# Two attention layers with context cross-attention and top-two expert routing

A Trainium2 kernel in raw Bass, and a series of changes to it. Each change is traced through the code, then its result is given.

The kernel takes 8 sequences of 56 tokens as four tiles of 112 tokens through two layers of self-attention, cross-attention over 1500 context keys and two mixtures of 8 experts. Each engine runs its own instruction stream: SP loads weights and context, Pool builds constants and splits keys, PE multiplies into the eight banks of `PS`, ACT applies functions, and DVE does normalisation, gating and the accumulation into `tc_`. Batches and experts run in `Fori` loops, in most of which two steps use the two halves `par` of double buffers. Counting semaphores written by hand order the engines: a producer increments on completion, a consumer waits for a count. On DVE the helper `seq` makes the engine wait for its own instruction through `dve_step`.

## The inputs

The reference program's inputs, by name, type and shape:

~~~text
x: float32 [8, 56, 128]
ctx_512: float32 [8, 1500, 64]
L0_xattn_ln1_g: float32 [128]
L0_xattn_ln1_b: float32 [128]
L0_xattn_ln2_g: float32 [128]
L0_xattn_ln2_b: float32 [128]
L0_xattn_a1_wq: float32 [16, 128, 32]
L0_xattn_a1_wk: float32 [16, 128, 32]
L0_xattn_a1_wv: float32 [16, 128, 32]
L0_xattn_a1_li1_w: float32 [512, 128]
L0_xattn_a1_li1_b: float32 [128]
L0_xattn_a1_lnx_g: float32 [128]
L0_xattn_a1_lnx_b: float32 [128]
L0_xattn_a1_lny_g: float32 [128]
L0_xattn_a1_lny_b: float32 [128]
L0_xattn_a1_ln3_g: float32 [128]
L0_xattn_a1_ln3_b: float32 [128]
L0_xattn_a1_li2_w: float32 [128, 512]
L0_xattn_a1_li2_b: float32 [512]
L0_xattn_a1_li3_w: float32 [512, 128]
L0_xattn_a1_li3_b: float32 [128]
L0_xattn_a2_wq: float32 [16, 128, 32]
L0_xattn_a2_wk: float32 [16, 64, 32]
L0_xattn_a2_wv: float32 [16, 64, 32]
L0_xattn_a2_li1_w: float32 [512, 128]
L0_xattn_a2_li1_b: float32 [128]
L0_xattn_a2_lnx_g: float32 [128]
L0_xattn_a2_lnx_b: float32 [128]
L0_xattn_a2_lny_g: float32 [64]
L0_xattn_a2_lny_b: float32 [64]
L0_xattn_a2_ln3_g: float32 [128]
L0_xattn_a2_ln3_b: float32 [128]
L0_xattn_a2_li2_w: float32 [128, 512]
L0_xattn_a2_li2_b: float32 [512]
L0_xattn_a2_li3_w: float32 [512, 128]
L0_xattn_a2_li3_b: float32 [128]
L0_ffn_ln1_g: float32 [128]
L0_ffn_ln1_b: float32 [128]
L0_ffn_attn_w: float32 [128, 128]
L0_ffn_ln2_g: float32 [128]
L0_ffn_ln2_b: float32 [128]
L0_ffn_gate_w: float32 [8, 128]
L0_ffn_gate_proj: float32 [8, 512, 128]
L0_ffn_up_proj: float32 [8, 512, 128]
L0_ffn_down_proj: float32 [8, 128, 512]
L1_xattn_Wq: float32 [128, 1024]
L1_xattn_Wk: float32 [64, 1024]
L1_xattn_Wv: float32 [64, 1024]
L1_xattn_Wo: float32 [1024, 128]
L1_xattn_bo: float32 [128]
L1_ffn_Wq: float32 [16, 128, 8]
L1_ffn_Wk: float32 [16, 128, 8]
L1_ffn_Wv: float32 [16, 128, 8]
L1_ffn_gate_W: float32 [128, 8]
L1_ffn_W1: float32 [8, 128, 512]
L1_ffn_b1: float32 [8, 512]
L1_ffn_W2: float32 [8, 512, 128]
L1_ffn_b2: float32 [8, 128]
L1_ffn_ln1_g: float32 [128]
L1_ffn_ln1_b: float32 [128]
L1_ffn_ln2_g: float32 [128]
L1_ffn_ln2_b: float32 [128]
~~~

## The kernel

This version passes the check below. Parts that the changes do not touch are left out, as marked.

~~~python
import concourse.bass as bass
import concourse.mybir as mybir
from contextlib import ExitStack
BATCH, SEQ, C = 8, 56, 128
KEYS, CTX = 1500, 64
HEADS = 16
TILES = 4
TP = BATCH * SEQ // TILES
TOK = BATCH * SEQ
KT = 12
KP = KEYS // KT
HQ = HEADS * SEQ
HQ_TILES = HQ // 128
HALF = HQ // 2
FF = 512
FCH = FF // 128
EXPERTS = 8
EPS = 1e-5
NEG = -1e30
SPAN = 500
SPANS = KEYS // SPAN
ROWS = ["L0_xattn_ln1_g", "L0_xattn_ln1_b", "L0_xattn_a1_li1_b", "L0_xattn_a1_li3_b",
        "L0_xattn_ln2_g", "L0_xattn_ln2_b", "L0_xattn_a2_li1_b", "L0_xattn_a2_li3_b",
        "L1_xattn_bo", "L1_ffn_ln1_g", "L1_ffn_ln1_b", "L1_ffn_ln2_g", "L1_ffn_ln2_b"]
COLS = ["L0_xattn_a1_lnx_g", "L0_xattn_a1_lnx_b", "L0_xattn_a1_lny_g", "L0_xattn_a1_lny_b",
# ... lines 26 to 32 left out
NCOLS = COL_B1 + EXPERTS * FCH
class Count:
    def __init__(self):
        self.n = 0
    def up(self, k=1):
        self.n += k
        return self.n
def build_program(nc, d, out):
    f32, f32r, i32 = mybir.dt.float32, mybir.dt.float32r, mybir.dt.int32
    ALU, ACT, AX = mybir.AluOpType, mybir.ActivationFunctionType, mybir.AxisListType
    with ExitStack() as ctx:
        def sb(name, shape, dt=f32):
            return ctx.enter_context(nc.sbuf_tensor(name, shape, dt))
        def sem(name):
            return ctx.enter_context(nc.semaphore(name))
        PS = ctx.enter_context(nc.psum_tensor("PS", [128, 8, 512], f32))
# ... lines 49 to 91 left out
        CT = sb("CT", [KP, KT, CTX])
# ... lines 93 to 102 left out
        def part(off, n):
            return arena[:, off:off + n]
        XX = part(0, KT * 128).rearrange("p (k n) -> p k n", k=KT)[0:KP]
        Y = part(1536, KEYS)
        V = part(3072, 2 * KT * 128).rearrange("p (b k n) -> p b k n", b=2, k=KT)[0:KP]
        P = part(6144, 3 * HQ).rearrange("p (b n) -> p b n", b=3)[0:KP]
        S = part(0, 2 * 16 * TP).rearrange("p (b h k) -> p b h k", b=2, h=16)[0:TP]
        Kblk = part(3584, 16 * TP).rearrange("p (c h k) -> p c h k", c=4, h=4)
        PT = part(5376, 2 * 4 * TP).rearrange("p (b h q) -> p b h q", b=2, h=4)[0:TP]
        VT = part(6272, TILES * 512).rearrange("p (t n) -> p t n", t=TILES)[0:TP]
        OT = part(8320, 2 * 512).rearrange("p (b n) -> p b n", b=2)[0:TP]
# ... lines 114 to 192 left out
        def row(name, t=TILES):
            v = rows[:, ROWS.index(name):ROWS.index(name) + 1, :]
            return v.broadcast_to([TP, t, C])
        def col(name):
            return cols[:, COLS.index(name):COLS.index(name) + 1]
        def static_and_loop(engine, step, last):
            step(0, 0, True)
            with engine.Fori(0, (last - 1) // 2) as i:
                step(2 * i + 1, 1, True)
                step(2 * i + 2, 0, True)
            step(last, last % 2, False)
        @block.sync
        def _(sp):
            sp.dma_start(x_in[:, :, :], d["x"].rearrange("(t p) c -> p t c", p=TP)).then_inc(x_loaded, 16)
            sp.dma_start(rows[:, :, :], d["rows"].partition_broadcast(TP)).then_inc(params_loaded, 16)
            sp.dma_start(cols[:, :], d["cols"]).then_inc(params_loaded, 16)
# ... lines 209 to 223 left out
            def load_pads(call, D, wk, wv):
                per = 128 // D
                sp.wait_ge(pads_zeroed, 2 * (call + 1))
                for r in range(per):
                    src = wk[r:HEADS:per].rearrange("g d c -> d g c")
# ... lines 229 to 235 left out
            def load_ct(n, par, has_next):
                sp.wait_ge(xx_ready, n + 1)
                sp.dma_start(CT[:, :, :], d["ctx"][bass.ds(n + 1, 1)].rearrange("b (p k) c -> p (b k) c", p=KP)) \
                    .then_inc(ct_loaded, 16)
            sp.dma_start(CT[:, :, :], d["ctx"][0:1].rearrange("b (p k) c -> p (b k) c", p=KP)).then_inc(ct_loaded, 16)
            with sp.Fori(0, BATCH - 1) as i:
                load_ct(i, 0, True)
            sp.wait_ge(proj_ps, 2)
            sp.dma_start(w_qL1, d["L1_Wq"]).then_inc(wL1_loaded, 16)
# ... lines 245 to 247 left out
            def load_expert0(e, par):
                for j, name in enumerate(("gp", "up", "dp")):
                    sp.dma_start(we[:, par, j * 512:(j + 1) * 512], d[name][bass.ds(e, 1)].rearrange("a p n -> (a p) n")) \
                        .then_inc(expert_loaded[par], 16)
            def load_expert1(e, par):
                for j, name in enumerate(("W1", "W2")):
                    sp.dma_start(we[:, par, j * 512:(j + 1) * 512], d[name][bass.ds(e, 1)].rearrange("a p n -> (a p) n")) \
                        .then_inc(expert_loaded[par], 16)
            def load_experts(call, load):
                load(0, 0)
                load(1, 1)
                with sp.Fori(0, EXPERTS // 2 - 1) as i:
                    for par in range(2):
                        sp.wait_ge(dn_ps, 2 * i + EXPERTS * call + par + 1)
                        load(2 * i + 2 + par, par)
            load_experts(0, load_expert0)
            load_pads(1, 64, d["L1_Wk"], d["L1_Wv"])
            def load_kv(n, par, first):
                g = n + BATCH
                sp.wait_ge(kab_ready, g)
                for j in range(2):
                    sp.dma_start(Y[j * CTX:(j + 1) * CTX, :], d["ctxT"][bass.ds(n, 1)].rearrange("a c k -> (a c) k")) \
                        .then_inc(y_loaded, 16)
                sp.wait_ge(pv_done, (g - 1) * KT)
                sp.dma_start(V[:, par, :, 0:CTX], d["ctx"][bass.ds(n, 1)].rearrange("b (p k) c -> p (b k) c", p=KP)) \
                    .then_inc(v_loaded[par], 16)
            sp.wait_ge(dn_ps, EXPERTS)
            with sp.Fori(0, BATCH // 2) as i:
                load_kv(2 * i, 0, True)
                load_kv(2 * i + 1, 1, True)
            load_experts(1, load_expert1)
            sp.wait_ge(tm_ready, 10)
            sp.dma_start(out.rearrange("(t p) c -> p t c", p=TP), x_in[:, :, :]).then_inc(out_stored, 16)
            sp.wait_ge(out_stored, 16)
        @block.gpsimd
        def _(pool):
            n = Count()
            def seq(ins):
                ins.then_inc(consts_step, 1)
                pool.wait_ge(consts_step, n.up())
            def zero_pads(call):
                pool.memset(wkpad[:, :, :], 0.0).then_inc(pads_zeroed, 1)
                pool.wait_ge(pads_zeroed, 2 * call + 1)
                pool.memset(wvpad[:, :, :], 0.0).then_inc(pads_zeroed, 1)
                pool.wait_ge(pads_zeroed, 2 * call + 2)
            seq(pool.memset(ones[:, :], 1.0))
            seq(pool.memset(ident[:, :], 0.0))
            seq(pool.affine_select(out=ident[:, :], in_=ident[:, :], compare_op=ALU.not_equal, fill=1.0,
                                   base=0, pattern=[[-1, 128]], channel_multiplier=1))
            seq(pool.memset(mask_blocks[:, :], 0.0))
            seq(pool.affine_select(out=mask_blocks[:, 0:SEQ], in_=mask_blocks[:, 0:SEQ], compare_op=ALU.is_ge,
                                   fill=NEG, base=SEQ - 1, pattern=[[0, SEQ]], channel_multiplier=-1))
            seq(pool.affine_select(out=mask_blocks[:, SEQ:TP], in_=mask_blocks[:, SEQ:TP], compare_op=ALU.is_ge,
                                   fill=NEG, base=-SEQ, pattern=[[0, SEQ]], channel_multiplier=1))
            seq(pool.memset(mask_later[:, :], 1.0))
            seq(pool.affine_select(out=mask_later[:, :], in_=mask_later[:, :], compare_op=ALU.is_gt, fill=0.0,
                                   base=0, pattern=[[1, TP]], channel_multiplier=-1))
            seq(pool.affine_select(out=mask_causal[:, :], in_=mask_blocks[:, :], compare_op=ALU.is_ge, fill=NEG,
                                   base=0, pattern=[[-1, TP]], channel_multiplier=1))
            for m, w, k in ((heads4, 32, 4), (heads16, 8, 16)):
                seq(pool.memset(m[:, :], 1.0))
                seq(pool.affine_select(out=m[:, :], in_=m[:, :], compare_op=ALU.is_ge, fill=0.0,
                                       base=0, pattern=[[-w, k]], channel_multiplier=1))
                seq(pool.affine_select(out=m[:, :], in_=m[:, :], compare_op=ALU.is_ge, fill=0.0,
                                       base=w - 1, pattern=[[w, k]], channel_multiplier=-1))
            zero_pads(0)
            seq(pool.memset(kB[64:128, :, :].bitcast(f32), 0.0))
            seq(pool.memset(kB[64:66, :, :].bitcast(f32), 1.0))
            seq(pool.memset(qB[64:128, :, :].bitcast(f32), 0.0))
            def self_attention(call, heads, chunk_of):
                pool.wait_ge(lin_moved, 12 if call == 0 else LIN_U1 + 8 + 3)
                for p in range(TILES):
                    for c in range(4):
                        if p >= 1:
                            pool.wait_ge(s_ps, 16 * call + 4 * (p - 1) + c + 1)
                        k = big2[:, chunk_of(c), p * TP:(p + 1) * TP].unsqueeze(1).broadcast_to([128, 4, TP])
                        m = heads[:, :] if call == 0 else heads[:, 4 * c:4 * c + 4]
                        pool.tensor_tensor(Kblk[:, c, :, :], k, m.unsqueeze(2).broadcast_to([128, 4, TP]), ALU.mult) \
                            .then_inc(kblk_ready, 1)
                    if call == 0 and p >= 1:
                        mask_pair(p - 1)
                if call == 0:
                    mask_pair(TILES - 1)
            def mask_pair(p):
                pool.wait_ge(sum_done, p + 1)
                pool.tensor_tensor(S[:, p % 2], S[:, p % 2], mask_later[:, :].unsqueeze(1).broadcast_to([TP, 16, TP]),
                                   ALU.mult).then_inc(masked, 1)
            self_attention(0, heads4, lambda c: c)
            def normalise(nb):
                pool.wait_ge(xxT_ps, SPANS * nb) if not isinstance(nb, int) or nb > 0 else None
                pool.wait_ge(ct_loaded, 16 * nb + 16)
                mean = cmean[:, bass.ds(nb * KT, KT)].unsqueeze(2).broadcast_to([KP, KT, CTX])
                rstd = crstd[:, bass.ds(nb * KT, KT)]
                pool.tensor_tensor(CT[:, :, :], CT[:, :, :], mean, ALU.subtract).then_inc(consts_step, 1)
                pool.wait_ge(consts_step, 2 * nb + (n.n + 1))
                for j in range(2):
                    ins = pool.tensor_tensor(XX[:, :, j * CTX:(j + 1) * CTX], CT[:, :, :],
                                             rstd.unsqueeze(2).broadcast_to([KP, KT, CTX]), ALU.mult)
                ins.then_inc(xx_ready, 1)
                pool.memset(gsp[:, :], 0.0).then_inc(consts_step, 1)
            def split_keys(g, par, src_sem, src_val):
                pool.wait_ge(src_sem, src_val)
                pool.tensor_tensor(kA[:, par, :], Y[:, :], ones[:, :].broadcast_to([128, KEYS]), ALU.mult) \
                    .then_inc(kstep, 1)
                pool.wait_ge(kstep, 2 * g + 1)
                pool.tensor_tensor(kA[64:128, par, :], Y[64:128, :], kA[64:128, par, :], ALU.subtract) \
                    .then_inc(kstep, 1)
                pool.wait_ge(kstep, 2 * g + 2)
                pool.tensor_tensor(kB[0:64, par, :], kA[0:64, par, :], ones[0:64, :].broadcast_to([64, KEYS]), ALU.mult) \
                    .then_inc(kab_ready, 1)
            def prep0(nb, par, has_next):
                if not isinstance(nb, int) or nb >= 2:
                    pool.wait_ge(pv_done, KT * (nb - 1))
                split_keys(nb, par, y_ready, SPANS * nb + SPANS)
                pool.tensor_copy(V[:, par, :, 0:CTX], XX[:, :, 0:CTX]).then_inc(v_ready, 1)
                if has_next:
                    pool.wait_ge(v_ready, nb + 1)
                    normalise(nb + 1)
            gsp = sb("gsp", [1, 1])
            kstep = sem("kstep")
            pool.wait_ge(stats_ready, 1)
            pool.wait_ge(proj_ps, 1)
            pool.memset(V[:, :, :, CTX:128], 1.0)
            normalise(0)
            prep0(0, 0, True)
            with pool.Fori(0, (BATCH - 2) // 2) as i:
                prep0(2 * i + 1, 1, True)
                prep0(2 * i + 2, 0, True)
            prep0(BATCH - 1, 1, False)
            n.up(2 * BATCH)
            pool.wait_ge(lin_ps, LIN_U0 + 4)
            zero_pads(1)
            def prep1(nb, par):
                g = nb + BATCH
                pool.wait_ge(pv_done, KT * (g - 1))
                split_keys(g, par, y_loaded, 32 * nb + 32)
            pool.wait_ge(dn_ps, EXPERTS)
            pool.memset(V[:, :, :, CTX:128], 1.0).then_inc(v_ready, 1)
            with pool.Fori(0, BATCH // 2) as i:
                prep1(2 * i, 0)
                prep1(2 * i + 1, 1)
            self_attention(1, heads16, lambda c: 0)
        @block.scalar
        def _(sc):
            fmT, lin, pts = Count(), Count(), Count()
            def move_fm(outs):
                sc.wait_ge(fmT_ps, fmT.up())
                for dst, g, b in outs:
                    if g is None:
                        ins = sc.activation(dst, PS[:, 7, 0:TOK], ACT.Identity)
                    else:
                        ins = sc.activation(dst, PS[:, 7, 0:TOK], ACT.Identity, bias=col(b), scale=col(g))
                ins.then_inc(fm_ready, 1)
            def move_lin(dst, n, func=ACT.Identity, bias=0.0, parts=128, view=None):
                sc.wait_ge(lin_ps, lin.up())
                src = PS[0:parts, (lin.n - 1) % 7, 0:n]
                sc.activation(dst, view(src) if view else src, func, bias=bias).then_inc(lin_moved, 1)
            def self_attention(call):
                def exp(p):
                    sc.wait_ge(s_shifted, TILES * call + p + 1)
                    sc.activation(S[:, p % 2], S[:, p % 2], ACT.Exp).then_inc(exp_done, 1)
# ... lines 409 to 423 left out
            def mlp(pre, c0):
                move_fm([(xn[:, :], pre + "ln3_g", pre + "ln3_b")])
                for c in range(FCH):
                    move_lin(big2[:, c, :], TOK, ACT.Gelu, cols[:, c0 + c:c0 + c + 1])
            def queries(nq):
                for c in range(nq):
                    move_lin(big1[:, c, :], TOK)
                for h in range(HEADS):
                    move_lin(qp[:, :, h, :], TOK, view=lambda s: s.rearrange("p (b q) -> p b q", b=BATCH))
            def cross(call, scale):
                def fills(nb):
                    for f in range(SPANS):
                        sc.wait_ge(xxT_ps, SPANS * nb + f + 1)
                        sc.activation(Y[:, f * SPAN:(f + 1) * SPAN], PS[:, f % 2, 0:SPAN], ACT.Identity,
                                      bias=col("L0_xattn_a2_lny_b"), scale=col("L0_xattn_a2_lny_g")) \
                            .then_inc(y_ready, 1)
                def step(b, par, has_next):
                    g0 = (b + BATCH * call) * KT
                    for kt in range(KT):
                        sc.wait_ge(st_ps, g0 + kt + 1)
                        if call or not isinstance(b, int) or b or kt >= 3:
                            sc.wait_ge(pv_done, g0 + kt - 2)
                        bank = 2 + 2 * (kt % 2)
                        sc.activation(P[:, kt % 3, :].rearrange("p (j n) -> p j n", j=2),
                                      PS[0:KP, bank:bank + 2, 0:HALF], ACT.Exp, scale=scale).then_inc(p_ready, 1)
                        if kt == 1 and has_next and call == 0:
                            sc.wait_ge(kab_ready, b + 1)
                            fills(b + 1)
                if call == 0:
# ... lines 453 to 472 left out
            def gate(call):
                sc.wait_ge(gate_in, call + 1)
                sc.activation(gt[:, 0], gt[:, 0], ACT.Exp).then_inc(gate_exp, 1)
# ... lines 476 to 478 left out
            def silu(e, par, has_next):
                for c in range(FCH):
                    m = e * FCH + c
                    sc.wait_ge(g_ps, m + 1)
                    if not isinstance(e, int) or m >= 2:
                        sc.wait_ge(mul_done, m - 1)
                    sc.activation(sg[:, c % 2, :], PS[:, 2 + c % 2, 0:TOK], ACT.Silu).then_inc(g_moved, 1)
# ... lines 486 to 498 left out
            def relu(e, par, has_next):
                for c in range(FCH):
                    m = e * FCH + c
                    sc.wait_ge(g_ps, m + 1 + EXPERTS * FCH)
                    if not isinstance(e, int) or e >= 2:
                        sc.wait_ge(dn_ps, e - 1 + EXPERTS)
                    sc.activation(act[:, par, c, :], PS[:, 2 + c % 2, 0:TOK], ACT.Relu,
                                  bias=cols[:, bass.ds(COL_B1 + m, 1)]).then_inc(g_moved, 1)
            static_and_loop(sc, relu, EXPERTS - 1)
        @block.vector
        def _(v):
            n, proj = Count(), Count()
            def seq(ins):
                ins.then_inc(dve_step, 1)
                v.wait_ge(dve_step, n.up())
            def rsqrt(y, var, tmp):
                seq(v.tensor_scalar(y.bitcast(i32), var.bitcast(i32), -0.5, 1597463007.0, ALU.mult, ALU.add))
                for _ in range(4):
                    seq(v.tensor_tensor(tmp, y, y, ALU.mult))
                    seq(v.scalar_tensor_tensor(tmp, tmp, -0.5, var, ALU.mult, ALU.mult))
                    seq(v.scalar_tensor_tensor(y, tmp, 1.5, y, ALU.add, ALU.mult))
            def layernorm(src, dst):
                for t in range(TILES):
                    ins = v.bn_stats(stats[:, t, :], src[:, t, :])
                seq(ins)
                for t in range(TILES):
                    ins = v.bn_aggr(mv[:, t, :], stats[:, t, :])
                seq(ins)
                seq(v.tensor_scalar(rs[:, 0, :], mv[:, :, 1], EPS, None, ALU.add))
                rsqrt(rs[:, 1, :], rs[:, 0, :], rs[:, 2, :])
                for t in range(TILES):
                    ins = v.tensor_scalar(dst[:, t, :], src[:, t, :], mv[:, t, 0:1], rs[:, 1, t:t + 1],
                                          ALU.subtract, ALU.mult)
                seq(ins)
            def tt(dst, a, b, op):
                seq(v.tensor_tensor(dst, a, b, op))
            def affine(dst, src, g, b):
                tt(dst, src, row(g), ALU.mult)
                tt(dst, dst, row(b), ALU.add)
            def proj_in():
                v.wait_ge(proj_ps, proj.up())
                return PS[0:TP, 0, :].rearrange("p (t c) -> p t c", t=TILES)
            def ready():
                v.engine_nop().then_inc(tm_ready, 1)
            def self_attention(call, scale, mask, D):
# ... lines 544 to 560 left out
                def sums(p):
                    v.wait_ge(exp_done, TILES * call + p + 1)
                    v.tensor_reduce(rsum[:, p % 2, :], S[:, p % 2], AX.X, ALU.add).then_inc(sum_done, 1)
                    v.wait_ge(sum_done, TILES * call + p + 1)
                    seq(v.reciprocal(rsum[:, p % 2, :], rsum[:, p % 2, :]))
                def output(p):
# ... lines 567 to 570 left out
                    v.tensor_tensor(dst.rearrange("p (h e) -> p h e", e=D),
                                    PS[0:TP, 6, 0:16 * D].rearrange("p (h e) -> p h e", e=D),
                                    rsum[:, p % 2, :].unsqueeze(2).broadcast_to([TP, 16, D]),
                                    ALU.mult).then_inc(o_sa_ready, 1)
                shift(0)
                for p in range(TILES):
# ... lines 577 to 580 left out
            def mlp(b1, b3, skip):
                tt(tb[:, :, :], proj_in(), tb[:, :, :], ALU.add)
                layernorm(tb, hat)
                ready()
                tt(tc_[:, :, :], tb[:, :, :], row(b3), ALU.add)
                tt(tc_[:, :, :], tc_[:, :, :], skip[:, :, :], ALU.add)
                tt(tc_[:, :, :], proj_in(), tc_[:, :, :], ALU.add)
            def cross(call):
                def split_queries(nb, par):
                    if call or not isinstance(nb, int) or nb >= 2:
                        v.wait_ge(pv_done, KT * (nb + BATCH * call - 1))
                    q = qp[:, bass.ds(nb, 1)].rearrange("p a h q -> p (a h q)")
                    v.tensor_copy(qA[:, par, :], q).then_inc(qs_ready, 1)
                    v.wait_ge(qs_ready, 2 * (nb + BATCH * call) + 1)
                    v.tensor_tensor(qB[0:64, par, :], q[0:64], qA[0:64, par, :], ALU.subtract).then_inc(qs_ready, 1)
                def maxima(nb, par):
# ... lines 597 to 601 left out
                    v.wait_ge(sc_max, (g + 1) * HQ_TILES * SPANS)
                    v.tensor_reduce(negm[:, :], mx[:, :, :], AX.X, ALU.max, negate=True).then_inc(negm_ready, 1)
                    v.wait_ge(negm_ready, 4 * g + 1)
                    v.tensor_copy(mhr[:, :], negm[:, :]).then_inc(negm_ready, 1)
# ... lines 606 to 612 left out
                def output(b):
# ... lines 614 to 618 left out
                    v.tensor_tensor(qp[0:64, bass.ds(b, 1)].rearrange("p a h q -> p (a h q)")
                                    .rearrange("p (j n) -> p j n", j=2),
                                    PS[0:64, 6:8, 0:HALF], rden[:, :].rearrange("p (j n) -> p j n", j=2),
                                    ALU.mult).then_inc(o_moved, 1)
                def step(b, par, has_next):
                    if has_next:
                        split_queries(b + 1, 1 - par)
                        maxima(b + 1, 1 - par)
                    output(b)
# ... lines 628 to 632 left out
            def gate(call):
                src = proj_in()
                seq(v.tensor_copy(lg[:, :, :], PS[0:TP, 0, 0:TILES * EXPERTS].rearrange("p (t e) -> p t e", t=TILES)))
                for t in range(TILES):
                    ins = v.max(top[:, t, :], lg[:, t, :])
                seq(ins)
                bc = lambda a: a.broadcast_to([TP, TILES, EXPERTS])
                v.tensor_tensor(gt[:, 0], lg[:, :, :], bc(top[:, :, 0:1]), ALU.subtract).then_inc(gate_in, 1)
                tt(gt[:, 1], lg[:, :, :], bc(top[:, :, 1:2]), ALU.is_gt)
                tt(gt[:, 2], lg[:, :, :], bc(top[:, :, 1:2]), ALU.is_equal)
                seq(v.tensor_reduce(gs[:, :], gt[:, 1], AX.X, ALU.add))
                tt(gt[:, 3, :, 0], gt[:, 2, :, 0], gs[:, :], ALU.add)
                for e in range(1, EXPERTS):
                    tt(gt[:, 3, :, e], gt[:, 3, :, e - 1], gt[:, 2, :, e], ALU.add)
                seq(v.scalar_tensor_tensor(gt[:, 2], gt[:, 3], 2.0, gt[:, 2], ALU.is_le, ALU.mult))
                tt(gt[:, 1], gt[:, 1], gt[:, 2], ALU.add)
                v.wait_ge(gate_exp, call + 1)
                tt(gt[:, 1], gt[:, 1], gt[:, 0], ALU.mult)
                seq(v.tensor_reduce(gs[:, :], gt[:, 1], AX.X, ALU.add))
                seq(v.reciprocal(gs[:, :], gs[:, :]))
                seq(v.tensor_tensor(comb[:, :, :].rearrange("p e t -> p t e"), gt[:, 1],
                                    gs[:, :].unsqueeze(2).broadcast_to([TP, TILES, EXPERTS]), ALU.mult))
                v.engine_nop().then_inc(comb_ready, 1)
            def add_expert(e, par, call):
                g = e + EXPERTS * call
                v.tensor_copy(cw[:, par, :], comb[:, bass.ds(e, 1), :].rearrange("p a t -> p (a t)")) \
                    .then_inc(cw_ready, 1)
                v.wait_ge(cw_ready, g + 1)
                v.wait_ge(dn_ps, g + 1)
                if call or not isinstance(e, int) or e:
                    v.wait_ge(dn_added, g)
                for t in range(TILES):
                    ins = v.scalar_tensor_tensor(tc_[:, t, :], PS[0:TP, 4 + par, t * C:(t + 1) * C],
                                                 cw[:, par, t:t + 1], tc_[:, t, :], ALU.mult, ALU.add)
                ins.then_inc(dn_added, 1)
            cw_ready = sem("cw_ready")
            o_step = sem("o_step")
            v.wait_ge(x_loaded, 16)
            layernorm(x_in, hat)
            layernorm(hat, hat)
            v.wait_ge(params_loaded, 32)
            affine(ta[:, :, :], hat[:, :, :], "L0_xattn_ln1_g", "L0_xattn_ln1_b")
            layernorm(ta, hat)
            ready()
            tt(tb[:, :, :], ta[:, :, :], row("L0_xattn_a1_li1_b"), ALU.add)
            v.wait_ge(craw_loaded, 16)
            for b in range(BATCH):
# ... lines 680 to 682 left out
                w = slice(b * KT, (b + 1) * KT)
                tt(cmean[:, w], cst[:, :, 1], cst[:, :, 4], ALU.add)
                tt(ctmp[:, 0, w], cst[:, :, 1], cst[:, :, 4], ALU.subtract)
                tt(ctmp[:, 1, w], cst[:, :, 2], cst[:, :, 5], ALU.add)
            seq(v.tensor_scalar(cmean[:, :], cmean[:, :], 0.5, None, ALU.mult))
            seq(v.tensor_scalar(ctmp[:, 0, :], ctmp[:, 0, :], 0.5, None, ALU.mult))
            tt(ctmp[:, 0, :], ctmp[:, 0, :], ctmp[:, 0, :], ALU.mult)
            seq(v.scalar_tensor_tensor(ctmp[:, 0, :], ctmp[:, 1, :], 1.0 / CTX, ctmp[:, 0, :], ALU.mult, ALU.add))
            seq(v.tensor_scalar(ctmp[:, 0, :], ctmp[:, 0, :], EPS, None, ALU.add))
            rsqrt(crstd[:, :], ctmp[:, 0, :], ctmp[:, 1, :])
            v.engine_nop().then_inc(stats_ready, 1)
            self_attention(0, 32 ** -0.5, mask_blocks, 32)
            mlp("L0_xattn_a1_li1_b", "L0_xattn_a1_li3_b", ta)
            layernorm(tc_, hat)
            affine(ta[:, :, :], hat[:, :, :], "L0_xattn_ln2_g", "L0_xattn_ln2_b")
            layernorm(ta, hat)
            ready()
            tt(tb[:, :, :], ta[:, :, :], row("L0_xattn_a2_li1_b"), ALU.add)
            cross(0)
            seq(v.tensor_scalar(qp[0:64, :, :, :].rearrange("p b h q -> p (b h q)"),
                                qp[0:64, :, :, :].rearrange("p b h q -> p (b h q)"),
                                col("L0_xattn_a2_lny_g")[0:64], col("L0_xattn_a2_lny_b")[0:64],
                                ALU.mult, ALU.add))
            v.engine_nop().then_inc(u_ready, 1)
            mlp("L0_xattn_a2_li1_b", "L0_xattn_a2_li3_b", ta)
            tt(x_in[:, :, :], x_in[:, :, :], tc_[:, :, :], ALU.add)
            layernorm(x_in, ta)
            layernorm(ta, hat)
            ready()
            tt(tb[:, :, :], proj_in(), ta[:, :, :], ALU.add)
            layernorm(tb, hat)
            ready()
            tt(tc_[:, :, :], x_in[:, :, :], tb[:, :, :], ALU.add)
            gate(0)
            def expert0(e, par, has_next):
                for c in range(FCH):
                    m = e * FCH + c
                    v.wait_ge(g_moved, m + 1)
                    if not isinstance(e, int) or e >= 2:
                        v.wait_ge(dn_ps, e - 1)
                    v.tensor_tensor(act[:, par, c, :], sg[:, c % 2, :], PS[:, 6 + c % 2, 0:TOK], ALU.mult) \
                        .then_inc(mul_done, 1)
                if not isinstance(e, int) or e:
                    add_expert(e - 1, 1 - par, 0)
            static_and_loop(v, expert0, EXPERTS - 1)
            add_expert(EXPERTS - 1, 1, 0)
            v.wait_ge(dn_added, EXPERTS)
            layernorm(tc_, hat)
            ready()
            tt(x_in[:, :, :], tc_[:, :, :], row("L1_xattn_bo"), ALU.add)
            cross(1)
            v.engine_nop().then_inc(u_ready, 1)
            tt(x_in[:, :, :], proj_in(), x_in[:, :, :], ALU.add)
            layernorm(x_in, ta)
            ready()
            self_attention(1, 128 ** -0.5, mask_causal, 8)
            v.wait_ge(o_sa_ready, 2 * TILES)
            layernorm(tb, hat)
            affine(tb[:, :, :], hat[:, :, :], "L1_ffn_ln1_g", "L1_ffn_ln1_b")
            tt(tb[:, :, :], tb[:, :, :], ta[:, :, :], ALU.add)
            ready()
            tt(x_in[:, :, :], x_in[:, :, :], tb[:, :, :], ALU.add)
            gate(1)
            v.wait_ge(combT_ps, 1)
            seq(v.tensor_copy(combT[:, :], PS[0:EXPERTS, 7, 0:TOK]))
            v.engine_nop().then_inc(combT_ready, 1)
            seq(v.tensor_copy(tc_[:, :, :], proj_in()))
            def expert1(e, par, has_next):
                if not isinstance(e, int) or e:
                    add_expert(e - 1, 1 - par, 1)
            static_and_loop(v, expert1, EXPERTS - 1)
            add_expert(EXPERTS - 1, 1, 1)
            v.wait_ge(dn_added, 2 * EXPERTS)
            layernorm(tc_, hat)
            affine(hat[:, :, :], hat[:, :, :], "L1_ffn_ln2_g", "L1_ffn_ln2_b")
            tt(x_in[:, :, :], x_in[:, :, :], hat[:, :, :], ALU.add)
            ready()
        @block.tensor
        def _(pe):
            tm, fm, lin, pts = Count(), Count(), Count(), Count()
            def to_fm(src):
                pe.wait_ge(tm_ready, tm.up())
                for t in range(TILES):
                    ins = pe.transpose(PS[:, 7, t * TP:(t + 1) * TP], src[:, t, :], ident[0:TP, 0:TP])
                ins.then_inc(fmT_ps, 1)
            def linear(products, nout, parts=128, offs=None):
                j = lin.n
                if j >= 7:
                    pe.wait_ge(lin_moved, j - 6)
                for i, (l, r) in enumerate(products):
# ... lines 773 to 775 left out
                    else:
                        ins = pe.matmul(PS[0:parts, j % 7, i * nout:(i + 1) * nout], l, r, start=True, stop=True)
                lin.up()
                ins.then_inc(lin_ps, 1)
            def project(lhs, w, chunks, width=C):
                for t in range(TILES):
                    for c in range(chunks):
                        ins = pe.matmul(PS[0:TP, 0, t * width:(t + 1) * width], lhs(c, t), w(c),
                                        start=c == 0, stop=c == chunks - 1)
                ins.then_inc(proj_ps, 1)
            def tok(tile, t):
                return tile[:, t * TP:(t + 1) * TP]
            def self_attention(call, q, D):
                last = lin.n
                pe.wait_ge(lin_moved, last)
                def scores(p):
                    for c in range(4):
                        pe.wait_ge(kblk_ready, 16 * call + 4 * p + c + 1)
                        if p >= 1:
                            pe.wait_ge(s_read, 16 * call + 4 * (p - 1) + c + 1)
                        pe.matmul(PS[0:TP, c, 0:4 * TP], q(c, p), Kblk[:, c, :, :].rearrange("p h k -> p (h k)"),
                                  start=True, stop=True).then_inc(s_ps, 1)
                def values(p):
                    if call == 0:
# ... lines 800 to 804 left out
                    def transposes(c):
                        if p * 4 + c >= 2:
                            pe.wait_ge(pt_moved, 16 * call + 4 * p + c - 1)
                        for h in range(4):
                            ins = pe.transpose(PS[0:TP, 4 + c % 2, h * TP:(h + 1) * TP], S[:, p % 2, 4 * c + h, :],
                                               ident[0:TP, 0:TP])
                        ins.then_inc(pt_ps, 1)
                    def weigh(c):
                        pe.wait_ge(pt_moved, 16 * call + 4 * p + c + 1)
                        for h in range(4):
                            hh = 4 * c + h
                            ins = pe.matmul(PS[0:TP, 6, hh * D:(hh + 1) * D], PT[:, c % 2, h, :],
                                            VT[:, p, hh * D:(hh + 1) * D], start=True, stop=True)
                        return ins
                    transposes(0)
# ... lines 820 to 824 left out
                def out_t(p):
                    pe.wait_ge(o_sa_ready, p + 1)
                    if p >= 1:
                        pe.wait_ge(oT_moved, p)
                    for c in range(4):
                        ins = pe.transpose(PS[:, 7, c * TP:(c + 1) * TP], OT[:, p % 2, c * 128:(c + 1) * 128],
                                           ident[0:TP, 0:TP])
                    ins.then_inc(oT_ps, 1)
# ... lines 833 to 839 left out
            def mlp(w):
                project(lambda c, t: tok(big1[:, c, :], t), lambda c: w[0][:, c * C:(c + 1) * C], 4)
                to_fm(hat)
                pe.wait_ge(fm_ready, fm.up())
                for c in range(FCH):
                    linear([(w[1][:, c * 128:(c + 1) * 128], xn[:, :])], TOK)
                pe.wait_ge(lin_moved, lin.n)
                project(lambda c, t: tok(big2[:, c, :], t), lambda c: w[2][:, c * C:(c + 1) * C], FCH)
            def queries(wq, nq, loaded, per):
                pe.wait_ge(fm_ready, fm.up())
                for c in range(nq):
                    linear([(wq[:, c * 128:(c + 1) * 128], xn[:, :])], TOK)
                pe.wait_ge(pads_loaded, loaded)
                pe.wait_ge(lin_moved, lin.n)
                for h in range(HEADS):
                    linear([(wkpad[:, h, :], big1[:, h // per, :])], TOK)
            def cross(call):
# ... lines 857 to 867 left out
                def score(nb, par, j):
                    g = nb + BATCH * call
                    if j == 0:
                        pe.wait_ge(kab_ready, g + 1)
                        pe.wait_ge(qs_ready, 2 * g + 2)
                        if call or not isinstance(nb, int) or nb >= 1:
# ... lines 874 to 877 left out
                    pe.matmul(PS[:, j % 2, 0:SPAN], qA[:, par, r * 128:(r + 1) * 128],
                              kA[:, par, s * SPAN:(s + 1) * SPAN], start=True, stop=True).then_inc(sc_ps, 1)
                def max_rows(nb):
                    g = nb + BATCH * call
                    pe.wait_ge(negm_ready, 4 * g + 4)
                    for j in range(HQ_TILES):
                        ins = pe.matmul(PS[64:66, j // 4, (j % 4) * 128:(j % 4 + 1) * 128], mhl[:, j, :], ident[:, :],
                                        start=True, stop=True)
                    ins.then_inc(mrow_ps, 1)
                def score_t(b, par, kt):
# ... lines 888 to 893 left out
                    for j in range(2):
                        bank = PS[0:KP, 2 + 2 * (kt % 2) + j, 0:HALF]
                        pe.matmul(bank, kA[:, par, keys], qA[:, par, j * HALF:(j + 1) * HALF], start=True, stop=False)
                        ins = pe.matmul(bank, kB[:, par, keys], qB[:, par, j * HALF:(j + 1) * HALF],
                                        start=False, stop=True)
                    ins.then_inc(st_ps, 1)
                def weigh(b, par, kt):
                    g0 = KT * (b + BATCH * call)
                    if kt == 0:
                        if call == 0:
                            pe.wait_ge(v_ready, b + 1)
                        else:
                            pe.wait_ge(v_loaded[par], (b - par) * 8 + 16)
                        if call or not isinstance(b, int) or b:
                            pe.wait_ge(o_moved, b + BATCH * call)
                    pe.wait_ge(p_ready, g0 + kt + 1)
# ... lines 910 to 940 left out
            def outputs(call, nq, per):
                pe.wait_ge(u_ready, call + 1)
                for c in range(nq):
                    linear([(wvpad[:, h, :], qp[:, :, h, :]) for h in range(c * per, (c + 1) * per)], TOK)
                pe.wait_ge(lin_moved, lin.n)
            def moe(call, gate_w):
# ... lines 947 to 951 left out
                def up(e, par, has_next):
                    pe.wait_ge(expert_loaded[par], (e - par) * (loads * 8) + (before + loads * 16))
                    for c in range(FCH):
                        m = e * FCH + c
                        if isinstance(m, int) and m < 2:
                            pass
                        elif call == 0:
                            pe.wait_ge(mul_done, m - 1)
                        else:
                            pe.wait_ge(g_moved, m - 1 + EXPERTS * FCH)
                        mm = pe.matmul(PS[:, 2 + c % 2, 0:TOK], w[:, par, 0, c * 128:(c + 1) * 128], xn[:, :],
                                       start=True, stop=True)
                        if call == 0:
                            mm = pe.matmul(PS[:, 6 + c % 2, 0:TOK], w[:, par, 1, c * 128:(c + 1) * 128], xn[:, :],
                                           start=True, stop=True)
                        mm.then_inc(g_ps, 1)
                def down(e, par):
                    if call == 0:
                        pe.wait_ge(mul_done, (e + 1) * FCH)
                    else:
                        pe.wait_ge(g_moved, (e + 1 + EXPERTS) * FCH)
                    if not isinstance(e, int) or e >= 2:
                        pe.wait_ge(dn_added, e + EXPERTS * call)
                    for t in range(TILES):
                        for c in range(FCH):
                            mm = pe.matmul(PS[0:TP, 4 + par, t * C:(t + 1) * C], tok(act[:, par, c, :], t),
                                           w[:, par, 2 - call, c * C:(c + 1) * C], start=c == 0, stop=c == FCH - 1)
                    mm.then_inc(dn_ps, 1)
                def step(e, par, has_next):
                    up(e, par, has_next)
                    if not isinstance(e, int) or e:
                        down(e - 1, 1 - par)
                    if call == 1 and isinstance(e, int) and e == 0:
                        pe.wait_ge(comb_ready, 2)
                        for t in range(TILES):
                            mm = pe.transpose(PS[0:EXPERTS, 7, t * TP:(t + 1) * TP], comb[:, :, t],
                                              ident[0:TP, 0:TP])
                        mm.then_inc(combT_ps, 1)
                        pe.wait_ge(combT_ready, 1)
                        project(lambda c, t: combT[:, t * TP:(t + 1) * TP], lambda c: b2[:, :], 1)
                static_and_loop(pe, step, EXPERTS - 1)
                down(EXPERTS - 1, 1)
            pe.wait_ge(consts_step, 18)
            to_fm(hat)
            pe.wait_ge(fm_ready, fm.up())
            pe.wait_ge(wA_loaded, 6 * 16)
            for c in range(4):
                linear([(w_q1[:, c * 128:(c + 1) * 128], xn[:, :])], TOK)
            for c in range(4):
                linear([(w_k1[:, c * 128:(c + 1) * 128], yn[:, :])], TOK)
            for p in range(TILES):
                linear([(tok(yn, p), w_v1)], 512, TP)
            self_attention(0, lambda c, p: tok(big1[:, c, :], p), 32)
            pe.wait_ge(oT_moved, TILES)
            mlp(w_a1)
            to_fm(hat)
            pe.wait_ge(wB_loaded, 8 * 16)
            queries(wq2, 4, 12 * 16, 4)
# ... lines 1010 to 1026 left out
            linear([(w_qkvL1[:, 1, :], xn[:, :])], TOK)
            linear([(tok(xn, p), w_qkvL1[:, 2, :]) for p in range(TILES)], C, TP, offs=True)
            self_attention(1, lambda c, p: tok(big1[:, 0, :], p), 8)
            to_fm(tb)
            moe(1, gate1)
def kernel(**inputs):
    import numpy as np
    import concourse.bacc as bacc
    from concourse.bass_utils import run_bass_kernel_spmd
    a = {k: np.asarray(v) for k, v in inputs.items()}
# ... lines 1037 to 1041 left out
    arrays = {
        "x": a["x"].reshape(TOK, C),
        "ctx": ctx,
        "ctxT": ctx.reshape(BATCH, KP, KT, CTX).transpose(0, 3, 2, 1).reshape(BATCH, CTX, KEYS),
        "rows": np.stack([a[n] for n in ROWS]),
        "cols": np.concatenate([np.stack([both(a[n]) for n in COLS], axis=1),
# ... lines 1048 to 1069 left out
    d = {k: nc.dram_tensor("in_" + k, v.shape, f32, kind="ExternalInput").ap() for k, v in arrays.items()}
    out = nc.dram_tensor("out", (TOK, C), f32, kind="ExternalOutput").ap()
# ... lines 1072 to 1075 left out
~~~

## The check

Each version is built for the chip and then run in the instruction-level simulator with its race detector on. The run must end, and the outputs must be finite and agree with the reference within bounds. A version can fail by a data race (a PSUM bank conflict among them), a semaphore race, a deadlock, NaN or inf, wrong values, a read of memory that it has not written, or a refusal by the build. The simulator fills memory that was never written with NaN and refuses most reads of bytes that still belong to an earlier tile.

## Change 1, to the kernel above

~~~diff
--- before.py
+++ after.py
@@ -370,9 +370,11 @@
             pool.memset(V[:, :, :, CTX:128], 1.0)
             normalise(0)
             prep0(0, 0, True)
-            with pool.Fori(0, (BATCH - 2) // 2) as i:
-                prep0(2 * i + 1, 1, True)
+            prep0(1, 1, True)
+            with pool.Fori(0, BATCH // 2 - 2) as i:
                 prep0(2 * i + 2, 0, True)
+                prep0(2 * i + 3, 1, True)
+            prep0(BATCH - 2, 0, True)
             prep0(BATCH - 1, 1, False)
             n.up(2 * BATCH)
             pool.wait_ge(lin_ps, LIN_U0 + 4)
@@ -659,8 +661,7 @@
                     .then_inc(cw_ready, 1)
                 v.wait_ge(cw_ready, g + 1)
                 v.wait_ge(dn_ps, g + 1)
-                if call or not isinstance(e, int) or e:
-                    v.wait_ge(dn_added, g)
+                v.wait_ge(dn_added, g + call + 1)
                 for t in range(TILES):
                     ins = v.scalar_tensor_tensor(tc_[:, t, :], PS[0:TP, 4 + par, t * C:(t + 1) * C],
                                                  cw[:, par, t:t + 1], tc_[:, t, :], ALU.mult, ALU.add)
@@ -712,21 +713,19 @@
             tt(tb[:, :, :], proj_in(), ta[:, :, :], ALU.add)
             layernorm(tb, hat)
             ready()
-            tt(tc_[:, :, :], x_in[:, :, :], tb[:, :, :], ALU.add)
+            v.tensor_tensor(tc_[:, :, :], x_in[:, :, :], tb[:, :, :], ALU.add).then_inc(dn_added, 1)
             gate(0)
             def expert0(e, par, has_next):
                 for c in range(FCH):
                     m = e * FCH + c
                     v.wait_ge(g_moved, m + 1)
-                    if not isinstance(e, int) or e >= 2:
-                        v.wait_ge(dn_ps, e - 1)
                     v.tensor_tensor(act[:, par, c, :], sg[:, c % 2, :], PS[:, 6 + c % 2, 0:TOK], ALU.mult) \
                         .then_inc(mul_done, 1)
                 if not isinstance(e, int) or e:
                     add_expert(e - 1, 1 - par, 0)
             static_and_loop(v, expert0, EXPERTS - 1)
             add_expert(EXPERTS - 1, 1, 0)
-            v.wait_ge(dn_added, EXPERTS)
+            v.wait_ge(dn_added, EXPERTS + 1)
             layernorm(tc_, hat)
             ready()
             tt(x_in[:, :, :], tc_[:, :, :], row("L1_xattn_bo"), ALU.add)
@@ -746,13 +745,13 @@
             v.wait_ge(combT_ps, 1)
             seq(v.tensor_copy(combT[:, :], PS[0:EXPERTS, 7, 0:TOK]))
             v.engine_nop().then_inc(combT_ready, 1)
-            seq(v.tensor_copy(tc_[:, :, :], proj_in()))
+            v.tensor_copy(tc_[:, :, :], proj_in()).then_inc(dn_added, 1)
             def expert1(e, par, has_next):
                 if not isinstance(e, int) or e:
                     add_expert(e - 1, 1 - par, 1)
             static_and_loop(v, expert1, EXPERTS - 1)
             add_expert(EXPERTS - 1, 1, 1)
-            v.wait_ge(dn_added, 2 * EXPERTS)
+            v.wait_ge(dn_added, 2 * EXPERTS + 2)
             layernorm(tc_, hat)
             affine(hat[:, :, :], hat[:, :, :], "L1_ffn_ln2_g", "L1_ffn_ln2_b")
             tt(x_in[:, :, :], x_in[:, :, :], hat[:, :, :], ALU.add)
@@ -971,7 +970,7 @@
                     else:
                         pe.wait_ge(g_moved, (e + 1 + EXPERTS) * FCH)
                     if not isinstance(e, int) or e >= 2:
-                        pe.wait_ge(dn_added, e + EXPERTS * call)
+                        pe.wait_ge(dn_added, e + EXPERTS * call + call + 1)
                     for t in range(TILES):
                         for c in range(FCH):
                             mm = pe.matmul(PS[0:TP, 4 + par, t * C:(t + 1) * C], tok(act[:, par, c, :], t),
~~~

It regroups the `prep0` calls around the `Fori` loop, makes each initial write of `tc_` increment `dn_added` with the waits on that semaphore renumbered, and removes the `dn_ps` wait in `expert0`. Two things are to be checked: whether every `dn_added` threshold matches the increments before it in both calls, and whether `act[:, par]` is overwritten only after `down(e - 2)` has read it.

In call 0 the sum into `tc_` takes `dn_added` to 1, and each of eight `add_expert` calls adds 1 on its last `scalar_tensor_tensor`. `v.wait_ge(dn_added, g + call + 1)` asks for `e + 1`, which is the sum and experts 0 to `e - 1`. The total of 9 is what `EXPERTS + 1` demands. In call 1 the copy makes 10, expert `e` asks for `e + 10`, and the end is 18, equal to `2 * EXPERTS + 2`. `down(e)` asks for `e + 1` or `e + 10`, so `add_expert(e - 2)`, the reader of bank `4 + par`, is done. Every threshold names the complete previous write.

`down(e - 2)` reads `act[:, par]` and takes `dn_ps` to `e - 1`. On DVE, `expert0(e - 1)` ends with `add_expert(e - 2)`, whose `v.wait_ge(dn_ps, g + 1)` already asks for `e - 1`. DVE passes it before `expert0(e)`, so the removed wait ordered nothing further.

The `prep0` calls run 0, 1, then 2 to 5 in two trips, then 6 and 7, with `par` equal to the batch's parity.

Verdict: it passes the check.

Result: the version passed the check.

## Change 2, to the kernel above

~~~diff
--- before.py
+++ after.py
@@ -712,7 +712,7 @@
             tt(tb[:, :, :], proj_in(), ta[:, :, :], ALU.add)
             layernorm(tb, hat)
             ready()
-            tt(tc_[:, :, :], x_in[:, :, :], tb[:, :, :], ALU.add)
+            v.tensor_tensor(tc_[:, :, :], x_in[:, :, :], tb[:, :, :], ALU.add).then_inc(dn_added, 1)
             gate(0)
             def expert0(e, par, has_next):
                 for c in range(FCH):
~~~

It issues the sum that initialises `tc_` before `gate(0)` without `seq`, and has it increment `dn_added` instead of `dve_step`. Two things are to be checked: whether the `dn_added` waits in `add_expert` and before `layernorm(tc_, hat)` are met only once the preceding write of `tc_` has landed, and whether the wait in `down` still keeps `PS` bank `4 + par` until `add_expert` has read it.

After the sum, `dn_added` stands at 1. `add_expert(e)` still waits for `g`, so in call 0 the value `e` is reached with experts 0 to `e - 2` added. Inside `add_expert` another wait covers the gap: the copy into `cw` sits behind the previous write of `tc_` in DVE's strict FIFO, and `v.wait_ge(cw_ready, g + 1)` waits for that copy. Before `layernorm(tc_, hat)` there is only `v.wait_ge(dn_added, EXPERTS)`. The sum and experts 0 to 6 make 8, so it opens while the four writes of expert 7 are outstanding.

In `down(e)` the count `e` now means that `add_expert(e - 2)` has finished, the reader of bank `4 + par`. The bank stays protected.

The first `bn_stats` reads `tc_[:, 0, :]`, which expert 7 writes behind its `cw_ready` wait with nothing ordering the two. That is a data race. `2 * EXPERTS` falls one short likewise, but later. The Trainium skill, page "VectorE: DVE Perf Modes", measured no stale read once one DVE operation intervenes, and three do here; the missing order is what the check rejects.

Verdict: it fails with a data race.

Result: the version failed with a data race.

~~~text
RaceCondition: Single-core race (core 0)
READ(tc_) without proper synchronization with prior op WRITE(tc_) which is DVE instruction #801, but this READ is only synchronized with DVE instructions through #800.
Prior Instruction I-2809 : DVE TensorScalarPtr wait:S[dn_added]>=7 out=[dt.float32@tc__set:[[512, 112], [1, 128]]] in=[dt.float32@PS_set+2560:[[4096, 112], [1, 128]], dt.float32@cw_set+4:[[8, 112], [1, 1]], dt.float32@tc__set:[[512, 112], [1, 128]]] op0=AluOpType.mult reverse0=False op1=AluOpType.add reverse1=False apply_transpose=False is_tensor_scalar_addr=False is_scalar_tensor_tensor=True is_tensor_tensor_scan=False negate_second_output=False 
Current Instruction I-2814 : DVE BNStats wait:S[dn_added]>=8 out=[dt.float32@stats_set:[[24, 112], [1, 6]]] in=[dt.float32@tc__set:[[512, 112], [1, 128]]] 
~~~

## Change 3, on top of change 1

~~~diff
--- before.py
+++ after.py
@@ -370,15 +370,14 @@
             pool.memset(V[:, :, :, CTX:128], 1.0)
             normalise(0)
             prep0(0, 0, True)
-            prep0(1, 1, True)
-            with pool.Fori(0, BATCH // 2 - 2) as i:
+            with pool.Fori(0, (BATCH - 2) // 2) as i:
+                prep0(2 * i + 1, 1, True)
                 prep0(2 * i + 2, 0, True)
-                prep0(2 * i + 3, 1, True)
-            prep0(BATCH - 2, 0, True)
             prep0(BATCH - 1, 1, False)
             n.up(2 * BATCH)
             pool.wait_ge(lin_ps, LIN_U0 + 4)
-            zero_pads(1)
+            pool.memset(wkpad[:, :, :], 0.0).then_inc(pads_zeroed, 1)
+            pool.memset(wvpad[:, :, :], 0.0).then_inc(pads_zeroed, 1)
             def prep1(nb, par):
                 g = nb + BATCH
                 pool.wait_ge(pv_done, KT * (g - 1))
~~~

It puts the `prep0` calls back into a loop of odd and even steps after `prep0(0, 0, True)`, and writes the second zeroing of `wkpad` and `wvpad` as two memsets without Pool waits. Two things are to be checked: whether the `pads_zeroed` wait in `load_pads` is met only after both memsets have landed, and whether the loop runs every batch once, in order, with its own `par`.

`zero_pads(0)` leaves `pads_zeroed` at 2, and each new memset adds 1 when it completes on all eight Q7 cores. `load_pads` in call 1 waits for `2 * (call + 1)`, which is 4, and 4 is reached only with both memsets landed. On Pool, `wkpad`, `wvpad` and the later `pool.memset(V[:, :, :, CTX:128], 1.0)` all begin at partition 0, so each Q7 core keeps its own partitions in all three, and the buffers differ. The first instruction after them that begins at partition 64 is the subtraction into `kA[64:128, par, :]`. It follows a `kstep` wait for the fill of all 128 partitions of `kA`, and each core does its share of that fill after its shares of the memsets. The dropped Pool waits therefore ordered nothing still needed.

`Fori(0, (BATCH - 2) // 2)` makes three trips with batches 1 and 2, 3 and 4, 5 and 6, between the static 0 and 7. Odd batches take `par` 1 and even ones 0. For batch 1 the wait is `pv_done >= 0`, which passes. Every batch runs once, in order.

Verdict: it passes the check.

Result: the version passed the check.

## Change 4, to the kernel above

~~~diff
--- before.py
+++ after.py
@@ -746,7 +746,7 @@
             v.wait_ge(combT_ps, 1)
             seq(v.tensor_copy(combT[:, :], PS[0:EXPERTS, 7, 0:TOK]))
             v.engine_nop().then_inc(combT_ready, 1)
-            seq(v.tensor_copy(tc_[:, :, :], proj_in()))
+            v.tensor_copy(tc_[:, :, :], proj_in()).then_inc(dn_added, 1)
             def expert1(e, par, has_next):
                 if not isinstance(e, int) or e:
                     add_expert(e - 1, 1 - par, 1)
~~~

It issues the copy of `proj_in()` into `tc_` ahead of `expert1` without `seq`, and has it increment `dn_added` instead of `dve_step`. Two things are to be checked: whether the final `dn_added` wait of `2 * EXPERTS` is met only after the last `add_expert` has written `tc_`, and whether each `add_expert` of the second call reads `tc_` only after the write before it has completed.

Call 0 leaves `dn_added` at 8, from eight `add_expert` calls. The copy into `tc_` makes it 9, and each expert of call 1 adds 1 on the last of its four `scalar_tensor_tensor` instructions. The closing `v.wait_ge(dn_added, 2 * EXPERTS)` asks for 16, which is 9 plus experts 0 to 6. It opens with the writes of `add_expert(EXPERTS - 1, 1, 1)` still outstanding.

`add_expert(e)` in call 1 waits for `e + 8`, a count reached with only experts 0 to `e - 2` added, and for expert 0 reached before the copy has completed. Here a second wait closes the gap. The copy into `cw` is queued on DVE behind the previous write of `tc_`, DVE's queue is strict FIFO, and `v.wait_ge(cw_ready, g + 1)` waits for it. These reads of `tc_` are ordered.

After the last `add_expert` no such instruction follows. `layernorm(tc_, hat)` issues `bn_stats` on `tc_[:, 0, :]` behind the wait for 16 alone, and that wait does not cover expert 7's write of the same columns. The read races with the write on DVE.

Verdict: it fails with a data race.

Result: the version failed with a data race.

~~~text
RaceCondition: Single-core race (core 0)
READ(tc_) without proper synchronization with prior op WRITE(tc_) which is DVE instruction #1240, but this READ is only synchronized with DVE instructions through #1239.
Prior Instruction I-3553 : DVE TensorScalarPtr wait:S[dn_added]>=15 out=[dt.float32@tc__set:[[512, 112], [1, 128]]] in=[dt.float32@PS_set+2560:[[4096, 112], [1, 128]], dt.float32@cw_set+4:[[8, 112], [1, 1]], dt.float32@tc__set:[[512, 112], [1, 128]]] op0=AluOpType.mult reverse0=False op1=AluOpType.add reverse1=False apply_transpose=False is_tensor_scalar_addr=False is_scalar_tensor_tensor=True is_tensor_tensor_scan=False negate_second_output=False 
Current Instruction I-3558 : DVE BNStats wait:S[dn_added]>=16 out=[dt.float32@stats_set:[[24, 112], [1, 6]]] in=[dt.float32@tc__set:[[512, 112], [1, 128]]] 
~~~

## Change 5, to the kernel above

~~~diff
--- before.py
+++ after.py
@@ -991,7 +991,7 @@
                         project(lambda c, t: combT[:, t * TP:(t + 1) * TP], lambda c: b2[:, :], 1)
                 static_and_loop(pe, step, EXPERTS - 1)
                 down(EXPERTS - 1, 1)
-            pe.wait_ge(consts_step, 18)
+            pe.wait_ge(consts_step, 17)
             to_fm(hat)
             pe.wait_ge(fm_ready, fm.up())
             pe.wait_ge(wA_loaded, 6 * 16)
~~~

It lowers the count of `consts_step` for which the tensor engine waits before its first `to_fm(hat)` from 18 to 17. Two things are to be checked: whether every constant the tensor engine reads on the strength of this wait, `ident` included, is complete at 17, and whether the memset of `qB[64:128]` is ordered by other semaphores before any later write or read of those rows.

Pool's `seq` calls raise `consts_step` in this order: `ones` 1, `ident` 2 and 3, `mask_blocks` 4 to 6, `mask_later` 7 and 8, `mask_causal` 9, `heads4` and `heads16` 10 to 15, the two memsets of `kB[64:128]` and `kB[64:66]` 16 and 17, `qB[64:128]` 18. Each `seq` waits before the next instruction issues, so 17 means the first seventeen are complete. `to_fm(hat)` reads `ident`, complete at 3, and the `linear` calls that follow read weights, `xn` and `yn`. Only the `qB` memset may be outstanding.

Pool waits for 18 itself before it enters `self_attention(0, heads4, lambda c: c)`, so no `kblk_ready` increment precedes that memset. PE's `scores` waits for `kblk_ready` before its first matmul, hence everything PE does from there, `cross` included, follows the memset. DVE reaches `cross(0)` only through `proj_in()` in its first `mlp`, which waits for a `proj_ps` increment that PE posts after those scores. The rows `qB[64:128]` are zeroed before `cross` can write or read them on either engine.

Verdict: it passes the check.

Result: the version passed the check.

## Change 6, to the kernel above

~~~diff
--- before.py
+++ after.py
@@ -310,7 +310,8 @@
                                        base=0, pattern=[[-w, k]], channel_multiplier=1))
                 seq(pool.affine_select(out=m[:, :], in_=m[:, :], compare_op=ALU.is_ge, fill=0.0,
                                        base=w - 1, pattern=[[w, k]], channel_multiplier=-1))
-            zero_pads(0)
+            pool.memset(wkpad[:, :, :], 0.0).then_inc(pads_zeroed, 1)
+            pool.memset(wvpad[:, :, :], 0.0).then_inc(pads_zeroed, 1)
             seq(pool.memset(kB[64:128, :, :].bitcast(f32), 0.0))
             seq(pool.memset(kB[64:66, :, :].bitcast(f32), 1.0))
             seq(pool.memset(qB[64:128, :, :].bitcast(f32), 0.0))
@@ -347,8 +348,7 @@
                 pool.memset(gsp[:, :], 0.0).then_inc(consts_step, 1)
             def split_keys(g, par, src_sem, src_val):
                 pool.wait_ge(src_sem, src_val)
-                pool.tensor_tensor(kA[:, par, :], Y[:, :], ones[:, :].broadcast_to([128, KEYS]), ALU.mult) \
-                    .then_inc(kstep, 1)
+                pool.tensor_copy(kA[:, par, :], Y[:, :]).then_inc(kstep, 1)
                 pool.wait_ge(kstep, 2 * g + 1)
                 pool.tensor_tensor(kA[64:128, par, :], Y[64:128, :], kA[64:128, par, :], ALU.subtract) \
                     .then_inc(kstep, 1)
~~~

It writes the first zeroing of `wkpad` and `wvpad` as two memsets without Pool waits, and fills `kA` in `split_keys` with `pool.tensor_copy` instead of a multiplication by `ones`. Two things are to be checked: whether `load_pads` passes its `pads_zeroed` wait only after both memsets have landed, and whether the copy rounds into `kA` as the product did, so that `Y - kA` holds the residual.

Each memset adds 1 to `pads_zeroed` on completion, and `load_pads` in call 0 waits for 2. The DMAs into the pads therefore start after both have landed, and this place holds.

The product by `ones` is an exact multiplication by 1.0, so the copy hands the same fp32 value to the same write into `kA`. The subtraction reads what `kA` stores, behind `kstep` at `2 * g + 1`, and leaves the residual. This place holds too.

What decides is the line behind the memsets, `seq(pool.memset(kB[64:128, :, :].bitcast(f32), 0.0))`. Pool now issues it with no wait after the memset of `wvpad`. The Trainium skill, page "GPSIMD Engine Reference", says that each Q7 core serves sixteen partitions of an instruction and starts the next one as soon as its own share is finished. The shares count from the instruction's first row, so in the `wvpad` memset rows 64 to 79 are core 4's share. The `kB` memset begins at row 64, so its first sixteen rows go to core 0. Core 0 can write those partitions, in another buffer, while core 4 still does, with no semaphore between them, which is a race between two Q7 cores.

Verdict: it fails with a data race.

Result: the version failed with a data race.

~~~text
RaceCondition: Serialization hazard (Pool instruction with Q7 core 4 writing SBUF partitions 64-79 then Pool instruction with Q7 core 0 writing SBUF partitions 64-79): the earlier instruction is Pool instruction #22 and engine Pool is only synchronized with Pool instructions through #20 when the current instruction issues; two Q7 cores both reading, or both writing, the same 16 SBUF partitions at the same time can corrupt data and hang the Pool engine (seen on trn2 hardware). Make the Pool engine wait for the earlier instruction's completion before it issues the current one.
Earlier instruction:
I-268 :  PL Memset out=[dt.float32@wvpad_set:[[2048, 128], [1, 2048]]] mode=Const constant=0  update:S[pads_zeroed]++1
Current instruction:
[cut]
~~~
